# A change to a kernel

A Trainium2 kernel in Tile. Each change is traced through the code before it is run; then its result is given, and at the end why.

## The inputs

From the reference program:

~~~python
kernel_name = 'mk_cond_resid_d1_seqx_r2_324d77'
_drawn_inputs = setup_inputs
def setup_inputs(seed: int=0):
    np.random.seed(seed)
    _w = jnp.asarray
    def _rec_inputs():
        import jax
        import jax.numpy as jnp
        _rk = jax.random.key(seed)
        x = 7.22e-05 + 1 * jax.random.normal(jax.random.fold_in(_rk, 1), (16, 512, 1024), jnp.float32)
        _lenS = 512 - jax.random.randint(jax.random.fold_in(_rk, 7), (16,), 0, max(1, 512 // 4) + 1, jnp.int32)
        _lenS2 = 512 - jax.random.randint(jax.random.fold_in(_rk, 8), (16,), 0, max(1, 512 // 4) + 1, jnp.int32)
        cond_2048 = jax.random.bernoulli(jax.random.fold_in(_rk, 11), 0.5063, (16, 1024)).astype(jnp.float32)
        return (x, cond_2048)
    x, cond_2048 = _rec_inputs()
    def _L0_cond_setup():
        import jax, jax.numpy as jnp
        import numpy as np
        NH = 8
        NEG = -1e+30
        key = jax.random.key(seed)
        k1, k2, k3, k4 = jax.random.split(key, 4)
        B, D, T = (4, 512, 1024)
        x = jax.random.normal(k1, (B, D, T), dtype=jnp.float32)
        mask = jax.random.randint(k2, (B, T), 0, 2).astype(jnp.float32)
        lim = float(np.sqrt(6.0 / (D + D)))
        Wq = jax.random.uniform(k3, (D, D), dtype=jnp.float32, minval=-lim, maxval=lim)
        Wo = jax.random.uniform(k4, (D, D), dtype=jnp.float32, minval=-lim, maxval=lim)
        return {'x': x, 'mask': mask, 'Wq': Wq, 'Wo': Wo}
    _L0_cond_all = _L0_cond_setup()
    _L0_cond_in = {k: v for k, v in _L0_cond_all.items() if k in ('Wq', 'Wo')}
    del _L0_cond_all
    return {'x': x, 'cond_2048': cond_2048, 'L0_cond_Wq': _L0_cond_in['Wq'], 'L0_cond_Wo': _L0_cond_in['Wo']}
def setup_inputs(seed=0):
    import zlib
    import numpy as np
    out = dict(_drawn_inputs(seed))
    spreads = {}
    factors = {}
    for name, (base, spread) in spreads.items():
        noise = np.random.default_rng([zlib.crc32(name.encode()), seed]).standard_normal(out[name].shape)
        drawn = base * np.exp(spread * noise) if base else spread * noise
        out[name] = jnp.asarray(drawn.astype(out[name].dtype))
    for name, factor in factors.items():
        out[name] = (out[name] * factor).astype(out[name].dtype)
    return out
~~~

## The kernel

This version passes the check below. Parts that the changes do not touch are left out, as marked.

~~~python
from contextlib import ExitStack, contextmanager
import numpy as np
import concourse.bacc as bacc
import concourse.bass as bass
import concourse.tile as tile
from concourse import mybir
from concourse.bass_utils import run_bass_kernel_spmd
from concourse.masks import make_identity
F32 = mybir.dt.float32
F32R = mybir.dt.float32r
F16 = mybir.dt.float16
I32 = mybir.dt.int32
AF = mybir.ActivationFunctionType
ALU = mybir.AluOpType
AX = mybir.AxisListType
PS = bass.MemoryType.PSUM
P = 128
D = 512
T = 1024
H = 8
DK = 64
NP = H // 2
DC = D // P
TB = T // P
SCALE = 0.125
NEG = -1.0e30
C = 544
CT = C - 512
CQ = C + 2
# ... lines 30 to 34 left out
SX = 256.0
SW = 4096.0
XMAX = 32768.0
WMAX = 16384.0
HPO = 300
FIRST = {544: 40, 528: 54, 512: 0}
class Fast:
    def __init__(self, ctx, tc, x, x_nat, mask_t, wq_t, wo_t, out):
# ... lines 43 to 49 stand in the diff
        self.one = pool("one", 1)
        self.dram = pool("dram", 8, space=bass.MemoryType.DRAM)
        self.ps_m = pool("ps_m", 2, space=PS)
        self.begun = ExitStack()
        self.ps_0 = self.begun.enter_context(tc.tile_pool(name="ps_0", bufs=2, space=PS))
        self.ps_w = self.begun.enter_context(tc.tile_pool(name="ps_w", bufs=1, space=PS))
        self.context_out, self.left, self.read, self.spots, self.spot_reads = None, [], [], False, []
        self.main = lambda: pool("ps_s", 1, space=PS).tile([P, 6, 512], F32, tag="s", name="pss")
        self.st = {}
# ... lines 59 to 64 left out
        self.src = {"q": wq_t, "o": wo_t}
        self.setup(mask_t)
    def sb(self, shape, dt, tag, bufs=1):
        return self.one.tile(shape, dt, tag=tag, bufs=bufs, name=tag)
    def pm(self, shape):
        return self.ps_m.tile(shape, F32, tag="m", name="pm")
    def setup(self, mask_t):
        nc, const = self.nc, self.const
        B = self.B
        fixed = self.fixed = lambda name, shape, dt=F32: const.tile(shape, dt, name=name)
        self.mt = fixed("mt", [P, B, TB])
        nc.sync.dma_start(out=self.mt, in_=mask_t)
        self.tri = fixed("tri", [P, P], F16)
        nc.vector.memset(self.tri, 1.0)
        nc.gpsimd.affine_select(out=self.tri, in_=self.tri, pattern=[[1, P]], compare_op=ALU.is_gt, fill=0.0,
                                base=0, channel_multiplier=-1)
        self.on16 = fixed("on16", [P, P], F16)
        nc.vector.memset(self.on16, 1.0)
        def iota(name, shape, pattern, base=0, mult=0, dt=F32):
            t = fixed(name, shape, dt)
            nc.gpsimd.iota(t, pattern=pattern, base=base, channel_multiplier=mult,
                           allow_small_or_imprecise_dtypes=True)
            return t
        self.tok = iota("tok", [P, TB], [[P, TB]], 0, 1)
        self.kk = iota("kk", [P, NB - 1], [[P, NB - 1]], P, 0)
        self.ionb = iota("ionb", [P, NB], [[1, NB]], 0, 0)
        self.io128 = iota("io128", [P, P], [[1, P]], 0, 0, F16)
        self.ident = fixed("ident", [P, P])
        make_identity(nc, self.ident)
        self.slot5 = iota("slot5", [P, 5], [[P, 5]], 0, 1)
        self.row = iota("row", [P, C - NMIN], [[1, C - NMIN]], NMIN, 0)
        self.n = fixed("n", [P, B])
        self.lo = fixed("lo", [P, B, TB], F16)
        self.oht = fixed("oht", [P, B, TB, NB], F16)
        self.hit = fixed("hit", [P, B, 5])
# ... lines 100 to 114 stand in the diff
        nc.vector.tensor_reduce(self.quad, self.ident.rearrange("p (r t) -> p r t", r=HG), AX.X, ALU.add)
# ... lines 116 to 122 stand in the diff
            nc.gpsimd.memset(t, 0.0)
        self.two = fixed("two", [P, DK], F16)
        nc.vector.tensor_tensor(self.two, self.ident[:, :DK], self.ident[:, DK:], ALU.add)
        self.big = fixed("big", [P, self.B + 2 * DC])
        self.par = fixed("par", [P, 2])
        nc.vector.tensor_tensor(self.par, self.quad[:, 0:2], self.quad[:, 2:4], ALU.add)
        self.low = fixed("low", [P, 1])
        nc.vector.tensor_reduce(self.low, self.ident.rearrange("p (r k t) -> p k r t", r=HG, k=2)[:, 1], AX.XY, ALU.add)
        self.sign = fixed("sign", [P, 1])
        nc.vector.tensor_scalar(self.sign, self.low, -2.0, 1.0, ALU.mult, ALU.add)
    def load(self, name, c, half=None, after=None):
        if name not in self.w:
            self.w[name] = tuple(self.fixed("w" + name + k, [P, DC, D], F16) for k in "hl")
        cols = slice(0, D) if half is None else slice(half * D // 2, (half + 1) * D // 2)
        raw = self.sb([P, D], F32, "xa", 13)[:, cols]
        self.once(self.nc.sync.dma_start(out=raw, in_=self.src[name][c * P:(c + 1) * P, cols]), after)
        self.raw[name, c, half] = raw, cols
    def split(self, name, c, half=None):
        nc = self.nc
        raw, cols = self.raw[name, c, half]
        hi, lo = (w[:, c, cols] for w in self.w[name])
# ... lines 144 to 152 stand in the diff
        key = self.sb([P, B], F32, "sc", 3)
# ... lines 154 to 190 stand in the diff
        NC = B * TB
        bs = slice(b0, b1)
        n = self.n[:, bs]
        mb, mh = self.act
        pr = self.pm([P, B, TB])
        nc.tensor.matmul(pr, lhsT=self.tri, rhs=mh, start=True, stop=False)
        for s in range(1, TB):
            nc.tensor.matmul(pr[:, :, s:], lhsT=self.on16, rhs=mh[:, :, :TB - s], start=False, stop=(s == TB - 1))
        pn = self.pm([P, B])
        for j in range(TB):
            self.pe = nc.tensor.matmul(pn, lhsT=self.on16, rhs=mh[:, :, j], start=(j == 0), stop=(j == TB - 1)).ins
        nc.vector.tensor_copy(n, pn)
        base = self.sb([P, B, TB], F32, "sc", 3)
        nc.vector.tensor_tensor(base, self.tok.unsqueeze(1).broadcast_to([P, B, TB]), pr, ALU.subtract)
        nc.vector.tensor_tensor(base, base, n.unsqueeze(2).broadcast_to([P, B, TB]), ALU.add)
        slot = self.sb([P, NC], F32, "sc", 3)
        s3 = slot.rearrange("p (b j) -> p b j", j=TB)
        nc.vector.tensor_tensor(s3, pr, base, ALU.subtract)
        nc.vector.tensor_tensor(s3, s3, mb, ALU.mult)
        nc.vector.tensor_tensor(s3, s3, base, ALU.add)
        far = self.sb([P, NC], F32, "tmp", 2)
        kept = self.kept[b0]
        nc.vector.tensor_scalar(far, slot, float(kept), float(5 * P - kept), ALU.is_ge, ALU.mult)
        nc.vector.tensor_tensor(slot, slot, far, ALU.add)
        ge = self.sb([P, NC, NB - 1], F16, "c", 4)
        nc.vector.tensor_tensor(ge, slot.unsqueeze(2).broadcast_to([P, NC, NB - 1]),
                                self.kk.unsqueeze(1).broadcast_to([P, NC, NB - 1]), ALU.is_ge)
        hi = self.sb([P, NC], F32, "tmp", 2)
        nc.vector.tensor_reduce(hi, ge, AX.X, ALU.add)
        nc.vector.scalar_tensor_tensor(self.lo[:, bs].rearrange("p b j -> p (b j)"), hi, -float(P), slot, ALU.mult, ALU.add)
        oh = self.sb([P, NC, NB], F16, "c", 4)
        nc.vector.tensor_tensor(oh, hi.unsqueeze(2).broadcast_to([P, NC, NB]),
                                self.ionb.unsqueeze(1).broadcast_to([P, NC, NB]), ALU.is_equal)
        for b in range(B):
            nc.vector.tensor_tensor(self.oht[:, b0 + b], oh[:, b * TB:(b + 1) * TB, :],
                                    self.tok.unsqueeze(2).broadcast_to([P, TB, NB]), ALU.mult)
    def facts(self, b0, b1):
        self.facts_sums(b0, b1)
        self.facts_end(b0, b1)
    def facts_sums(self, b0, b1):
        nc = self.nc
        B = b1 - b0
        bs = slice(b0, b1)
        n, ok = self.n[:, bs], self.ok[:, bs]
        nc.vector.tensor_tensor(self.hit[:, bs], self.slot5.unsqueeze(1).broadcast_to([P, B, 5]),
                                n.unsqueeze(2).broadcast_to([P, B, 5]), ALU.is_lt)
        nc.vector.tensor_tensor(self.npad[:, bs], self.cap[:, bs], n, ALU.subtract)
        t = self.sb([P, B], F32, "sc", 3)
        nc.vector.tensor_scalar(ok, n, float(NMIN), None, ALU.is_ge)
        nc.vector.tensor_tensor(t, n, self.cap[:, bs], ALU.is_le)
        nc.vector.tensor_tensor(ok, ok, t, ALU.mult)
        mb = self.sb([P, B, TB], F32, "sc", 3)
        nc.vector.tensor_scalar(mb, self.mt[:, bs], 0.5, None, ALU.is_gt)
        nc.vector.tensor_tensor(mb, self.mt[:, bs], mb, ALU.is_equal)
        e = self.sb([P, B], F32, "sc", 3)
        nc.vector.tensor_reduce(e, mb, AX.X, ALU.add)
        eh = self.sb([P, B], F16, "eh")
        nc.vector.tensor_copy(eh, e)
        self.whole_masks = eh
    def facts_end(self, b0, b1):
        nc = self.nc
        B = b1 - b0
        ok = self.ok[:, b0:b1]
        t = self.sb([P, B], F32, "sc", 3)
        pe = self.pm([P, B])
        nc.tensor.matmul(pe, lhsT=self.on16, rhs=self.whole_masks, start=True, stop=True)
        nc.vector.tensor_scalar(t, pe, float(T), None, ALU.is_equal)
        nc.vector.tensor_tensor(ok, ok, t, ALU.mult)
    def hot(self, b):
        nc = self.nc
        ol = self.st[b]["ol"] = self.sb([P, TB, P], F16, "tmp", 2)
        lo = self.lo[:, b]
        nc.vector.tensor_tensor(ol, self.io128.unsqueeze(1).broadcast_to([P, TB, P]),
                                lo.unsqueeze(2).broadcast_to([P, TB, P]), ALU.is_equal)
    def index(self, b):
        nc = self.nc
        s = self.st[b]
        ol = s["ol"]
        pi = self.spot(NB)
# ... lines 270 to 276 stand in the diff
            group = self.group[b]
            if b == group[-1] and self.kept[b] > 512:
                s["tails"] = self.sb([P, 1], I32, "tails", 3)
                for k, o in enumerate(group):
                    nc.vector.tensor_copy(s["tails"][k * CT:(k + 1) * CT], self.st[o]["idx"][:CT, 4:5])
            s["hr"] = self.sb([P, C - NMIN], F32, "hr", 2)
            A = s["A"] = self.wide[b]
            s["hr"] = s["hr"][:, :A - NMIN]
            nc.vector.tensor_scalar(s["hr"], self.row[:, :A - NMIN], self.n[:, b:b + 1], None, ALU.is_lt)
            s["nh"] = self.sb([P, C - NMIN], F32, "nh", 3)[:, :A - NMIN]
            nc.vector.tensor_scalar(s["nh"], self.row[:, :A - NMIN], self.n[:, b:b + 1], None, ALU.is_ge)
    @contextmanager
    def behind(self, *ins):
        with ExitStack() as st:
            for i in ins:
                st.enter_context(self.tc.issue_after(i))
            yield
    def once(self, dma, after):
        if after is not None:
            self.tc.add_manual_dep(dma.ins, after.name,
                                   mybir.DependencyInfo(mybir.DependencyClass.Sync, mybir.DependencyReason.DATA),
                                   reason="other transfers come first")
    def warm(self, n):
        t = self.ps_w.tile([P, 4, P], F32, tag="av", name="warm")
        with self.behind(self.pe):
            for _ in range(n):
                self.nc.tensor.matmul(t, lhsT=self.on16, rhs=self.on16.unsqueeze(1).broadcast_to([P, 4, P]), start=True, stop=True)
# ... lines 304 to 316 left out
    def post(self, transfer, before=None, urgent=True):
# ... lines 318 to 338 left out
    def rows(self, idx, tile):
        n = idx.shape[0]
        with self.behind(*self.pool):
            dma = self.nc.gpsimd.indirect_dma_start(out=tile[:n], out_offset=None, in_=self.x,
                                                    in_offset=bass.IndirectOffsetOnAxis(ap=idx, axis=0))
        self.once(dma, self.beat)
# ... lines 345 to 348 left out
    def gather_now(self, b, j):
        s = self.st[b]
        if j < 4:
            s["xa"].append(self.rows(s["idx"][:, j:j + 1], self.sb([P, D], F32, "xa", 13)))
        else:
# ... lines 354 to 364 stand in the diff
        with self.behind(*self.exp):
# ... lines 366 to 373 stand in the diff
        self.st[b]["xm"].append(t)
    def xsplit(self, dst, src, scaled=False):
        nc = self.nc
        with self.tc.high_priority(offset=HPO):
            if scaled:
                nc.vector.tensor_copy(self.xh[dst], src)
                self.xs = nc.vector.tensor_tensor(self.xl[dst], src, self.xh[dst], ALU.subtract).ins
            else:
                nc.scalar.activation(self.xh[dst], src, AF.Copy, scale=SX)
                self.xs = nc.vector.scalar_tensor_tensor(self.xl[dst], src, SX, self.xh[dst], ALU.mult, ALU.subtract).ins
    def range_x(self, b, c):
# ... lines 385 to 391 stand in the diff
        k = self.B + DC * "qo".index(name) + c
        self.nc.vector.tensor_reduce(self.big[:, k:k + 1], self.w[name][0][:, c, :], AX.X, ALU.max, apply_absolute_value=True)
    def ranges(self):
        nc, B = self.nc, self.B
        ok = self.sb([P, B + 2 * DC], F16, "okr")
# ... lines 397 to 401 left out
        nc.vector.tensor_reduce(least, pe, AX.X, ALU.min)
        nc.vector.tensor_scalar(least, least, float(P), None, ALU.is_equal)
        nc.vector.tensor_scalar(self.ok, self.ok, least, None, ALU.mult)
    def xt(self, b, k):
        nc, s = self.nc, self.st[b]
        A = s["A"]
        n = P if k < 4 else A - 512
        if n:
            x = s["xa"][k] if k < 4 else s["xt"]
            if b == 0:
                pt = self.ps_0.tile([P, 2, D], F32, tag="s", name="pss")[:, 0, :DC * n].rearrange("p (c n) -> p c n", c=DC)
            else:
                pt = self.pm([P, DC, n])
            for c in range(DC):
                self.pe = nc.tensor.transpose(pt[:, c, :], x[:n, c * P:(c + 1) * P], self.ident[:n, :n]).ins
# ... lines 417 to 433 stand in the diff
            s["q"] = self.sb([P, DC, CQ], F32, "q")
        A = s["A"]
        cols = slice(0, A // 2) if g == 0 else slice(A // 2, A + 2)
        pq = self.pm([P, A // 2 + 2])[:, :cols.stop - cols.start]
        wh, wl = self.w["q"]
        k = 0
        for c in range(DC):
            for w, xx in ((wh, self.xh), (wh, self.xl), (wl, self.xh)):
                self.beat = nc.tensor.matmul(pq, lhsT=w[:, c, e * P:(e + 1) * P], rhs=xx[:, c, cols],
                                             start=(k == 0), stop=(k == 3 * DC - 1)).ins
                k += 1
        with self.tc.high_priority(offset=HPO):
            nc.scalar.activation(s["q"][:, e, cols], pq, AF.Copy, scale=1.0 / (SX * SW))
# ... lines 447 to 452 stand in the diff
        q = s["q"][:, e, :A]
        full = self.sb([P, 3, C], F16, "hl", 2)
        hl = full[:, :, :A]
        nc.vector.tensor_copy(hl[:, 0, :], q)
        nc.vector.tensor_tensor(hl[:, 1, :], q, hl[:, 0, :], ALU.subtract)
        self.last_hl = nc.vector.tensor_copy(hl[:, 2, :], hl[:, 0, :]).ins
        S = C if A > 512 else A
# ... lines 460 to 462 left out
        xx = self.sb([P, 4, C], F16, "xx", 5)[:, :, :S]
        def spread():
            lo, up = slice(0, DK), slice(DK, P)
# ... lines 466 to 471 left out
    def squares(self, v, dst, act=False, first=False):
        nc = self.nc
        sq = self.sb([P, H, DK], F32, "tmp", 2)[:, :v.shape[1]]
        if act:
            i = nc.scalar.activation(sq, v, AF.Square).ins
            if first:
                self.exp = [i]
        else:
            nc.vector.tensor_tensor(sq, v, v, ALU.mult)
        nc.vector.tensor_reduce(dst, sq, AX.X, ALU.add)
    def value(self, b, e):
        nc, s = self.nc, self.st[b]
        if e == 0:
            s["sd"] = self.sb([P, DC, H], F32, "sd")
        pv = self.pm([P, 4, P])
        for k in range(4):
            if b == 0:
                nc.tensor.transpose(pv[:, k, :], s["q"][:, e, k * P:(k + 1) * P], self.ident)
            else:
                for h in range(2):
                    nc.tensor.matmul(pv[:, k, h * DK:(h + 1) * DK], lhsT=s["xx"][e][:, 2 * h, k * P:(k + 1) * P],
                                     rhs=self.two, start=True, stop=True)
        v = self.sb([P, 4, P], F32, "v", 6)
        with self.tc.high_priority(offset=HPO):
            nc.scalar.copy(v, pv)
        s["v"].append(v)
        self.squares(v.rearrange("p k (h d) -> p (k h) d", h=2), s["sd"][:, e, :], e < 2 if b == 0 else e == 0, b == 0)
    def tail_copy(self, b, g):
# ... lines 500 to 502 left out
        self.nc.scalar.copy(self.qt.rearrange("p k r t -> p k (r t)").rearrange("p k (r t) -> p k r t", t=n),
                            s["q"][:, 2 * g:2 * g + 2, 512:512 + n].unsqueeze(2).broadcast_to([P, 2, r, n]))
    def value_tail(self, b, g):
# ... lines 506 to 543 left out
        with self.tc.high_priority(offset=HPO):
# ... lines 545 to 549 left out
        s["at"] = self.spotted(nc.tensor.matmul(pb, lhsT=m.broadcast_to([P, P]), rhs=self.ident[:, :HG], start=True, stop=True)).ins
        nm = self.sb([P, HG + 1], F32, "nm", 4)
        with self.tc.high_priority(offset=HPO):
# ... lines 553 to 567 left out
    def means(self, b):
        nc, s = self.nc, self.st[b]
        s["mq"] = self.sb([P, DC], F32, "mq", 3)
        nc.vector.tensor_scalar(s["mq"], s["q"][:, :, s["A"]], SX, None, ALU.mult)
    def tail_scores(self, b, p):
        nc, s = self.nc, self.st[b]
        A = s["A"]
# ... lines 575 to 599 left out
    def scores(self, b, p, u):
        nc, s = self.nc, self.st[b]
        A = s["A"]
# ... lines 603 to 607 left out
        first = FIRST[A]
# ... lines 609 to 612 left out
        for j, (k, i, at) in enumerate(places):
# ... lines 614 to 640 left out
        for j in (3, 0, 1, 2):
            k, i, at = places[j]
# ... lines 643 to 649 left out
    def attend(self, b, p, after=None):
        nc, s = self.nc, self.st[b]
        A = s["A"]
# ... lines 653 to 655 left out
        first = []
        exps = self.left if after else []
        for g in (1, 0):
            cols = slice(g * CH, (g + 1) * CH)
            for i in range(3, -1, -1):
                for k in (1, 0):
# ... lines 662 to 667 left out
                    first = first or [mm.ins]
        self.pend = b, p, pav, exps
        self.spot_reads = []
    def attend_tail(self):
# ... lines 672 to 674 left out
        A = s["A"]
# ... lines 676 to 683 left out
        with self.tc.high_priority(offset=HPO):
# ... lines 685 to 689 left out
    def recip_sums(self, b, p):
        nc, s = self.nc, self.st[b]
        hs, g = slice(2 * p, 2 * p + 2), p // 2
# ... lines 693 to 695 left out
        nc.vector.tensor_tensor(m[:, :, :4], s["z"][:, hs, :],
                                corr[:, p % 2 * 2:p % 2 * 2 + 2].unsqueeze(2).broadcast_to([P, 2, 4]), ALU.subtract)
        n = s["A"] - 512
        for h in range(2 if n else 0):
            q = (2 * p + h) % HG
            rows = slice(q * CT, q * CT + n)
            nc.vector.tensor_tensor(m[:n, h, 4:5], s["zt"][rows, g:g + 1], corr[rows, HG:], ALU.subtract)
        nc.vector.tensor_scalar(r, r, 1e-35, 1.0 / SX, ALU.max, ALU.mult)
        nc.vector.reciprocal(r, r)
        nc.vector.tensor_tensor(m, m, self.hit[:, b, :].unsqueeze(1).broadcast_to([P, 2, 5]), ALU.mult)
    def recip_rows(self, b, p):
# ... lines 707 to 713 left out
        with self.tc.high_priority(offset=HPO):
# ... lines 715 to 717 left out
        A = s["A"]
        rb = self.sb([P, C], F32, "rb", 2)[:, :A]
        for k in range(2):
            nc.sync.dma_start(out=rb[k * DK:(k + 1) * DK, :], in_=rd[5 * k:5 * k + 5, :].rearrange("k t -> (k t)")[:A]
                              .unsqueeze(0).broadcast_to([DK, A]))
        s.setdefault("rb", {})[p] = rb
    def norm_part(self, b, p, cols):
        nc, s = self.nc, self.st[b]
        c = s["c"][p][:, cols]
        self.once(nc.vector.tensor_tensor(c, c, s["rb"][p][:, cols], ALU.mult), self.beat)
        n = max(cols.start, NMIN)
        if n < cols.stop:
            t = s["c"][p][:, n:cols.stop]
            nc.vector.scalar_tensor_tensor(t, s["nh"][:, n - NMIN:cols.stop - NMIN], s["mq"][:, p:p + 1], t, ALU.mult, ALU.add)
        ch, cl = s["ch"][:, p, cols], s["cl"][:, p, cols]
        nc.vector.tensor_copy(ch, c)
        nc.vector.tensor_tensor(cl, c, ch, ALU.subtract)
    def norm(self, b, p):
# ... lines 736 to 739 left out
        if p == 0:
            s["ch"] = self.sb([P, NP, 512], F16, "ch", 2) if b < self.B - 1 else self.xh[:, :, :512]
            s["cl"] = self.sb([P, NP, 512], F16, "cl", 2) if b < self.B - 1 else self.xl[:, :, :512]
            if self.kept[b] > 512:
                if k == 0:
# ... lines 745 to 756 stand in the diff
        nc.vector.scalar_tensor_tensor(c[:, NMIN:A], s["nh"], s["mq"][:, p:p + 1], c[:, NMIN:A], ALU.mult, ALU.add)
        ch, cl = s["ch"][:, p, :], s["cl"][:, p, :]
        nc.vector.tensor_copy(ch, c[:, :512])
        nc.vector.tensor_tensor(cl, c[:, :512], ch, ALU.subtract)
        if self.kept[b] > 512:
# ... lines 762 to 764 left out
    def product(self, ch, cl, cols, po=None, es=range(DC)):
        nc = self.nc
        if po is None:
            po = self.pm([P, D])
        wh, wl = self.w["o"]
        for e in es:
            for k, (a, w) in enumerate(((ch, wh), (ch, wl), (cl, wh))):
# ... lines 772 to 775 left out
    def plus(self, x, po):
        return self.nc.vector.scalar_tensor_tensor(x, po, 1.0 / (SX * SW), x, ALU.mult, ALU.add).ins
    def project(self, b, i, *part):
        s = self.st[b]
        po = self.product(s["ch"], s["cl"], slice(i * P, (i + 1) * P), *part)
        x = s["xa"][i]
        with self.tc.high_priority(offset=HPO):
# ... lines 783 to 788 left out
    def late_now(self, b, j, tag, bufs):
        s = self.st[b]
        idx = s["tails"][:len(self.group[b]) * CT] if j == 4 else s["idx"][:P if j < 8 else T - self.kept[b] - 3 * P, j:j + 1]
        s.setdefault("xi", {})[j] = self.rows(idx, self.sb([P, D], F32, tag, bufs)), idx
    def project_tail(self, b, *part):
# ... lines 794 to 797 left out
        po = self.product(*s["ct"], slice(0, m), *part)
        if m > n:
            us = self.sb([P, D], F32, "tmp", 2)
            nc.scalar.activation(us[n:m], po[n:m], AF.Copy, scale=1.0 / (SX * SW))
# ... lines 802 to 805 left out
    def project_means(self, b):
# ... lines 807 to 809 left out
        m = self.sb([P, 2, NP, n], F16, "um")
        for k, o in enumerate(group):
            mq = self.st[o]["mq"]
            nc.vector.tensor_copy(m[:, 0, :, k], mq)
            nc.vector.tensor_tensor(m[:, 1, :, k], mq, m[:, 0, :, k], ALU.subtract)
        po = self.product(m[:, 0], m[:, 1], slice(0, n))
        us = self.sb([P, D], F32, "tmp", 2)
        nc.scalar.activation(us[:n], po[:n], AF.Copy, scale=1.0 / (SX * SW))
# ... lines 818 to 821 left out
        for k, row in enumerate(rows):
# ... lines 823 to 826 left out
    def rest(self, b, j):
        s = self.st[b]
        def add():
# ... lines 830 to 838 left out
    def scatter_now(self, idx, x):
# ... lines 840 to 842 left out
        self.once(dma, self.beat)
        i = dma.ins
        self.tc.declare_no_dep(i, group="scatter", reason="the slots of all batches are different rows")
# ... lines 846 to 848 left out
    def last(self, b):
# ... lines 850 to 858 left out
        chunk = lambda i: slice(i * P, (i + 1) * P)
        self.recip_sums(b, 3)
        self.product(s["ch"], s["cl"], chunk(0), pos[0], range(2))
# ... lines 862 to 864 left out
        self.product(s["ch"], s["cl"], chunk(0), pos[0], range(2, 3))
        for i in (1, 2):
            self.product(s["ch"], s["cl"], chunk(i), pos[i], range(3))
        self.product(s["ch"], s["cl"], chunk(3), pos[3], range(1))
        half = s["A"] // 2
        self.norm_part(b, 3, slice(0, half))
        self.read = []
        for i in (0, 1):
            self.project(b, i, pos[i], range(3, DC))
        self.norm_part(b, 3, slice(half, 2 * half))
        self.product(s["ch"], s["cl"], chunk(3), pos[3], range(1, 3))
        for i in (2, 3):
            self.project(b, i, pos[i], range(3, DC))
    def run(self, flag):
        B = self.B
        L = lambda f, *a: lambda: f(*a)
        S = [(p, i) for p in range(NP) for i in range(4)]
# ... lines 882 to 884 left out
        def xt(n):
            return [(0.45, L(self.xt, n, c)) for c in range(4)] + [(0.25, L(self.xt, n, 4))]
        def query(n, e, g):
            u = [(1.37, L(self.query, n, e, g))]
            return u + [(0, L(self.qsplit, n, e))] if g else u
        def value(n, e):
            return [(0.45, L(self.value, n, e))]
# ... lines 892 to 898 left out
            for k, b in enumerate(g):
                self.group[b] = g
                rests.setdefault(min(e + 1 + (k if e < B - 3 else k // 2), B - 1), []).append(b)
            tails[e + 1] = e
        for b in range(2):
# ... lines 904 to 915 stand in the diff
        for k in range(2 * DC):
            self.sum_half(0, k)
# ... lines 918 to 925 stand in the diff
            self.xt(0, k)
            self.warm(2)
        for c in range(DC):
            self.load("q", c, 1, self.pe)
        def index1():
            with self.behind(self.last_xs):
                self.hot(1)
                self.index(1)
        g1 = [(0, L(self.gather, 1, j)) for j in range(5)]
        def rest1():
            with self.behind(self.last_xx):
                for k in range(DC, 2 * DC):
                    self.load_half(1, k)
        def shift0():
            with self.tc.high_priority(offset=HPO):
                self.shift(0, 0)
        first = query(0, 0, 0) + xt(0)[3:] + [(0, L(self.facts, 0, 2))] + query(0, 1, 0) + query(0, 0, 1)
# ... lines 943 to 949 stand in the diff
        with self.behind(self.st[0]["top"]):
            for _, f in query(0, 1, 1)[1:] + query(0, 2, 1)[1:]:
                f()
        first_top = self.st[0]["top"]
        self.begun.close()
        self.ps = self.main()
        def apart(f, *a):
            def run():
                with self.behind(first_top):
                    f(*a)
# ... lines 960 to 970 stand in the diff
        todo, carry = [], []
        if True:
            stack = ExitStack()
            for b in range(B + 1):
                o, n = b - 1, b + 1
                if b == 1:
                    self.spots = True
                    stack.enter_context(self.tc.manual_schedule(engines={mybir.EngineType.PE}))
# ... lines 979 to 993 left out
                vt = lambda o, g: [(0.25, L(self.value_tail, o, g))] if self.wide[o] > 512 else []
                pk, tp, bt = ((lambda o, g, f=f, c=c: [(c, L(f, o, g))]) for f, c in ((self.peaks, 0), (self.top, 0.1), (self.bottom, 0.1)))
                new = [g for g in groups if b == g[0] - 2], [g for g in groups if b == g[0] - 1]
                if n < B:
                    q, x, v = (lambda e, g: query(n, e, g)), xt(n)[2 if b == 0 else 0:], (lambda e: [(0.25, L(self.value, n, e))])
                    tc, tv = ((lambda g, f=f, c=c: [(c, L(f, n, g))]) for f, c in ((self.tail_copy, 0), (self.value_tail, 0.25)))
                    rng = [(0, L(self.range_x, n, c)) for c in range(DC)]
                    ahead = b + 2 < B
                    hot, index = ([(c, L(f, b + 2))] if ahead else [] for f, c in ((self.hot, 0), (self.index, 0.2)))
                    take = [(0, L(self.gather, b + 2, j)) for j in range(5 if self.wide[b + 2] > 512 else 4)] if ahead else []
                    if self.wide[n] == 512:
                        tc = tv = lambda g: []
                    if b:
# ... lines 1007 to 1009 left out
                        plan = {(0, 0): sums + x[:2], (0, 1): x[2:4],
                                (3, 0): rows + x[4:] + q(0, 0) + second, (3, 1): carry + pre + q(0, 1),
                                (5, 1): value(b, 3) + vt(b, 1) + pk(b, 1), (6, 0): post,
                                (7, 0): third + q(1, 0), (7, 1): q(1, 1) + tp(b, 1) + P_(0) + bt(b, 1), (8, 0): tc(0) + v(0) + end + rng[:2],
                                (10, 0): tv(0) + tail + q(2, 0), (11, 0): hot + rng[2:],
                                (12, 0): q(2, 1), (12, 1): index + P_(1) + v(1), (13, 0): take[:3],
                                (14, 1): rest + pk(n, 0), (16, 0): P_(2) + take[3:], (16, 1): q(3, 0) + tp(n, 0) + q(3, 1),
                                (17, 0): bt(n, 0) + v(2) + tc(1) + [(0, L(self.means, n))]}
                        carry = P_(3)
                    else:
                        m = sums + x + pk(b, 1)
                        for g in new[0]:
                            m += [(0, permute), (0, L(self.active, *g))]
# ... lines 1023 to 1025 left out
                        m += hot + q(1, 0) + q(1, 1) + tc(0) + v(0) + index + take
                        m += rng[:2] + tv(0) + rng[2:] + q(2, 0) + v(1)
                        m += q(2, 1) + pk(n, 0) + tp(n, 0) + q(3, 0) + bt(n, 0)
                        m += q(3, 1) + v(2) + tc(1) + [(0, L(self.means, n))]
                    if b == 0:
                        k = next(k for k, (c, f) in enumerate(m) if f is index[0][1])
                        for c in range(DC):
                            m.insert(k + 1 + 3 * c, (0, L(self.split, "o", c)))
                else:
# ... lines 1035 to 1040 left out
                    plan = {(0, 0): sums, (1, 1): second, (3, 0): rows + carry + value(b, 3) + pk(b, 1),
# ... lines 1042 to 1045 left out
                if b == 0:
                    m = begin + m
                if b + 2 < B:
                    self.start(b + 2)
                    for c in range(DC):
                        at = 3 * c + (0 if b else 4)
                        free.setdefault(at, []).append(L(self.load_all, b + 2, c, None if b else first_top))
                        free.setdefault(at + 4, []).append(L(self.sum_half, b + 2, c))
# ... lines 1054 to 1056 left out
                share = [(0, 0) if i is None else ((0, 0.3), (0.4, 0.4), (1.3, 1.3), (1.2, 1.2))[i] for _, i in S]
# ... lines 1058 to 1071 left out
                for st, (p, i) in enumerate(S):
# ... lines 1073 to 1075 left out
                    if i is not None and i % 2 == 0:
                        self.scores(b, p, i // 2)
                    fill(st, 0)
                    if i == 0:
                        for f in todo:
                            f(self.last_xt if p == 0 and b + 1 < B else self.beat)
                        if p % 2 == 0 and (b or p) and self.wide[b] > 512:
                            self.tail_scores(b, p // 2)
# ... lines 1084 to 1090 stand in the diff
                    fill(st, 1)
                    if i == 3:
                        todo.append(lambda after=None, b=b, p=p: self.attend(b, p, after))
                        if p < 3:
                            free.setdefault(st + 1, []).append(L(self.recip_sums, b, p))
# ... lines 1096 to 1101 left out
        self.nc.vector.tensor_reduce(bad, self.ok[0:1, :], AX.X, ALU.add)
        self.nc.vector.tensor_scalar(flag, bad, -1.0, float(B), ALU.mult, ALU.add)
def general_batch(tc, pools, consts, b, x, mask, out):
# ... lines 1105 to 1107 left out
    bs = bass.ds(b, 1)
    xt = big.tile([P, TB, D], F32, name="g_xt")
    nc.sync.dma_start(out=xt, in_=x[bs].rearrange("o (j p) d -> p (o j) d", p=P))
    cm = big.tile([P, T], F32, name="g_cm")
    nc.scalar.dma_start(out=cm, in_=mask[bs].broadcast_to([P, T]))
# ... lines 1113 to 1115 left out
    neg = big.tile([P, T], F32, name="g_neg")
    nc.vector.tensor_scalar(neg, cm, -1.0, -NEG, ALU.add, ALU.mult)
    xT = big.tile([P, DC, T], F32, name="g_xT")
    for c in range(DC):
        for g in range(2):
            pt = ps_t.tile([P, 4, P], F32, name="g_pt")
            for k in range(4):
                nc.tensor.transpose(pt[:, k, :], xt[:, 4 * g + k, c * P:(c + 1) * P], ident)
            nc.vector.tensor_copy(xT[:, c, g * 512:(g + 1) * 512], pt.rearrange("p k t -> p (k t)"))
    qT = big.tile([P, DC, T], F32, name="g_qT")
# ... lines 1126 to 1138 left out
    for i in range(TB):
        ctx = wrk.tile([P, D], F32, name="g_ctx")
        for h in range(H):
            r0, e = (h % 2) * DK, h // 2
            ps = ps_s.tile([P, T], F32, name="g_ps")
# ... lines 1144 to 1146 left out
            lg = wrk.tile([P, T], F32, name="g_lg")
            nc.vector.scalar_tensor_tensor(lg, ps, SCALE, cm, ALU.mult, ALU.mult)
            nc.vector.tensor_tensor(lg, lg, neg, ALU.add)
            nc.vector.tensor_scalar(lg, lg, rm[:, i:i + 1], None, ALU.mult)
# ... lines 1151 to 1198 left out
def attention_kernel(tc, x, x_nat, mask_t, mask, wq_t, wo_t, out):
    nc = tc.nc
    B = x.shape[0] // T
    with tc.tile_pool(name="flag", bufs=1) as fp:
# ... lines 1203 to 1207 left out
        with tc.If(bad > 0):
            first = nc.vector.memset(flag, 0)
            for i in fast.scatters:
                tc.add_manual_dep(first.ins, i.name, mybir.DependencyInfo(mybir.DependencyClass.Sync, mybir.DependencyReason.DATA),
# ... lines 1212 to 1214 left out
    B = x.shape[0]
# ... lines 1216 to 1231 left out
    B, d, t = x.shape
    return np.ascontiguousarray(np.transpose(r.results[0]["y_out"].reshape(B, t, d), (0, 2, 1)))
~~~

## The check

Each version is built for the chip and then run in the instruction-level simulator with its race detector on. The run must end, and the outputs must be finite and agree with the reference within bounds. A version can fail by a data race, a semaphore race, a deadlock, NaN or inf, wrong values, a read of memory that it has not written, or a refusal by the build. The simulator fills memory that was never written with NaN and refuses most reads of bytes that still belong to an earlier tile. Tile gives a tile its slot at its first write; tiles of one tag take their slots in the order in which the code first writes them, while other ready work may be reordered; a deadlock over slots is found when the kernel is built.

## Change 1, to the kernel above

~~~diff
--- before.py
+++ after.py
@@ -43,7 +43,7 @@
         self.tc, self.nc = tc, tc.nc
         self.x, self.x_nat, self.out = x, x_nat, out
         self.B = B = x.shape[0] // T
-        self.wide = [C if b < 5 else 528 if b < B - 2 else 512 for b in range(B)]
+        self.wide = [512 if b in (0, B - 2, B - 1) else C if b < 5 else 528 for b in range(B)]
         self.kept = [C if b < B - 2 else 512 for b in range(B)]
         pool = lambda name, bufs, **k: ctx.enter_context(tc.tile_pool(name=name, bufs=bufs, **k))
         self.const = pool("const", 1)
@@ -100,15 +100,19 @@
         self.npad = fixed("npad", [P, B])
         self.ok = fixed("ok", [P, B])
         self.cap = fixed("cap", [P, B])
-        for a in sorted(set(self.wide)):
-            k = self.wide.index(a)
-            nc.gpsimd.memset(self.cap[:, k:k + self.wide.count(a)], float(a))
-        self.later16 = fixed("later16", [P, B - 2, TB], F16)
-        self.at16 = fixed("at16", [P, B - 2, B - 2], F16)
-        self.base = fixed("base", [P, B - 2])
-        self.first_row = fixed("first_row", [1, B - 2], I32)
+        nc.gpsimd.memset(self.cap, float(C))
+        for a in (528, 512):
+            nc.gpsimd.memset(self.cap[:, self.wide.index(a, 1):], float(a))
+        nc.gpsimd.memset(self.cap[:, 0:1], float(self.wide[0]))
+        self.given16 = fixed("given16", [P, B, TB], F16)
+        self.act16 = fixed("act16", [P, B, TB], F16)
+        self.rank = fixed("rank", [P, B])
+        self.base = fixed("base", [P, B])
+        self.first_row = fixed("first_row", [1, B], I32)
         self.qt = fixed("qt", [P, 2, HG, CT])
-        self.number = iota("number", [P, B - 2], [[1, B - 2]], 2, 0)
+        self.number = iota("number", [P, B], [[1, B]], 0, 0)
+        self.place = iota("place", [P, B], [[1, B]], -1, 0)
+        nc.gpsimd.memset(self.place[:, 0:1], float(B - 1))
     def setup2(self):
         nc, fixed = self.nc, self.fixed
         self.quad = fixed("quad", [P, HG])
@@ -116,7 +120,7 @@
         self.xh = fixed("xh", [P, DC, CQ], F16)
         self.xl = fixed("xl", [P, DC, CQ], F16)
         for t in (self.xh, self.xl):
-            nc.gpsimd.memset(t[:, :, C + 1:], 0.0)
+            nc.gpsimd.memset(t[:, :, self.wide[0]:self.wide[0] + 2], 0.0)
         self.rcol = [fixed("rcol%d" % k, [P, P]) for k in range(2)]
         self.smcol = [fixed("smcol%d" % k, [P, P]) for k in range(2)]
         for t in self.rcol + self.smcol:
@@ -144,9 +148,9 @@
         nc.scalar.activation(hi, raw, AF.Copy, scale=SW)
         nc.vector.scalar_tensor_tensor(lo, raw, SW, hi, ALU.mult, ALU.subtract)
     def order(self):
-        nc, B = self.nc, self.B - 2
-        mh = self.later16
-        nc.vector.tensor_scalar(mh, self.mt[:, 2:], 0.5, None, ALU.is_gt)
+        nc, B = self.nc, self.B
+        mh = self.given16
+        nc.vector.tensor_scalar(mh, self.mt, 0.5, None, ALU.is_gt)
         pn = self.pm([P, B])
         for j in range(TB):
             nc.tensor.matmul(pn, lhsT=self.on16, rhs=mh[:, :, j], start=(j == 0), stop=(j == TB - 1))
@@ -154,37 +158,29 @@
         nc.vector.scalar_tensor_tensor(key, pn, 32.0, self.number, ALU.mult, ALU.add)
         more = self.sb([P, B, B], F16, "c", 4)
         nc.vector.tensor_tensor(more, key.unsqueeze(1).broadcast_to([P, B, B]), key.unsqueeze(2).broadcast_to([P, B, B]), ALU.is_gt)
-        rank = self.sb([P, B], F32, "sc", 3)
-        nc.vector.tensor_reduce(rank, more, AX.X, ALU.add)
-        nc.vector.tensor_scalar(rank, rank, 2.0, None, ALU.add)
-        at = self.at16
-        nc.vector.tensor_tensor(at, rank.unsqueeze(1).broadcast_to([P, B, B]), self.number.unsqueeze(2).broadcast_to([P, B, B]),
+        nc.vector.tensor_reduce(self.rank, more, AX.X, ALU.add)
+    def permute(self, b0, b1):
+        nc, B, n = self.nc, self.B, b1 - b0
+        at, mh = self.sb([P, n, B], F16, "c", 4), self.given16
+        self.at16 = at
+        nc.vector.tensor_tensor(at, self.rank.unsqueeze(1).broadcast_to([P, n, B]), self.place[:, b0:b1].unsqueeze(2).broadcast_to([P, n, B]),
                                 ALU.is_equal)
-        who = self.sb([P, B, B], F16, "c", 4)
-        nc.vector.tensor_tensor(who, at, self.number.unsqueeze(1).broadcast_to([P, B, B]), ALU.mult)
-        nc.vector.tensor_reduce(self.base, who, AX.X, ALU.add)
-        nc.vector.tensor_copy(self.first_row, self.base[0:1, :])
-        nc.vector.tensor_scalar(self.base, self.base, float(T), None, ALU.mult)
-    def permute(self):
-        nc, B = self.nc, self.B - 2
-        at, mh = self.at16, self.later16
-        each = self.sb([P, B, TB, B], F16, "ch", 2)
-        nc.vector.tensor_tensor(each, at.unsqueeze(2).broadcast_to([P, B, TB, B]),
-                                mh.rearrange("p b j -> p j b").unsqueeze(1).broadcast_to([P, B, TB, B]), ALU.mult)
+        each = self.sb([P, n, TB, B], F16, "ch", 2)
+        nc.vector.tensor_tensor(each, at.unsqueeze(2).broadcast_to([P, n, TB, B]),
+                                mh.rearrange("p b j -> p j b").unsqueeze(1).broadcast_to([P, n, TB, B]), ALU.mult)
         with nc.allow_low_precision(reason="one of the terms is 0 or 1, the others are 0"):
-            nc.vector.tensor_reduce(self.later16, each, AX.X, ALU.add)
+            nc.vector.tensor_reduce(self.act16[:, b0:b1], each, AX.X, ALU.add)
+    def sources(self, b0, b1):
+        nc, B, n = self.nc, self.B, b1 - b0
+        who = self.sb([P, n, B], F16, "c", 4)
+        base = self.base[:, b0:b1]
+        nc.vector.tensor_tensor(who, self.at16, self.number.unsqueeze(1).broadcast_to([P, n, B]), ALU.mult)
+        nc.vector.tensor_reduce(base, who, AX.X, ALU.add)
+        nc.vector.tensor_copy(self.first_row[:, b0:b1], base[0:1, :])
+        nc.vector.tensor_scalar(base, base, float(T), None, ALU.mult)
     def active(self, b0, b1):
-        nc = self.nc
-        if b0:
-            mh = self.later16[:, b0 - 2:b1 - 2]
-            self.act = mh, mh
-            return
-        B = b1 - b0
-        mb = self.sb([P, B, TB], F32, "sc", 3)
-        nc.vector.tensor_scalar(mb, self.mt[:, b0:b1], 0.5, None, ALU.is_gt)
-        mh = self.sb([P, B, TB], F16, "mh")
-        nc.vector.tensor_copy(mh, mb)
-        self.act = mb, mh
+        mh = self.act16[:, b0:b1]
+        self.act = mh, mh
     def slots(self, b0, b1):
         nc = self.nc
         B = b1 - b0
@@ -270,7 +266,7 @@
         for j in range(TB):
             self.pe = self.spotted(nc.tensor.matmul(pi, lhsT=ol[:, j, :], rhs=self.oht[:, b, j, :], start=(j == 0), stop=(j == TB - 1))).ins
         s["idx"] = self.sb([P, NB], I32, "idx", 7)
-        base = float(b * T) if b < 2 else self.base[:, b - 2:b - 1]
+        base = self.base[:, b:b + 1]
         i = s["at"] = nc.vector.tensor_scalar(s["idx"], pi, base, None, ALU.add).ins
         self.spot_reads += [i] * self.spots
         with self.behind(i):
@@ -354,11 +350,17 @@
             s["xt"] = self.rows(s["idx"][:s["A"] - 512, 4:5], self.sb([P, D], F32, "xt"))
     def start(self, b):
         s = self.st[b] = {"xa": [], "xx": [], "v": [], "c": [], "nm": [], "corr": [], "xm": []}
-        s["ms2"] = self.sb([P, 2 * DC], F32, "ms2", 2)
+        s["ms2"] = self.sb([P, 2 * DC], F32, "ms2", 3)
+    def source(self, b):
+        self.st[b]["row"] = self.nc.values_load(self.first_row[0:1, b:b + 1], engines=[mybir.EngineType.SP], min_val=0,
+                                                max_val=self.B - 1, skip_runtime_bounds_check_because="a rank's batch is one of all")
     def load_half(self, b, k, after=None):
         c, h = k // 2, k % 2
+        if k == 0:
+            self.source(b)
         t = self.sb([P, T // 2], F32, *((("xm", 2), ("ub", 3), ("xi", 8), ("xi", 8))[k // 2 if b < 2 else 0]))
-        self.once(self.nc.sync.dma_start(out=t, in_=self.x_nat[b, c * P:(c + 1) * P, h * T // 2:(h + 1) * T // 2]), after)
+        src = self.x_nat[bass.ds(self.st[b]["row"], 1), c * P:(c + 1) * P, h * T // 2:(h + 1) * T // 2].rearrange("o p t -> (o p) t")
+        self.once(self.nc.sync.dma_start(out=t, in_=src), after)
         self.st[b]["xm"].append(t)
     def sum_half(self, b, k):
         s = self.st[b]
@@ -366,8 +368,7 @@
             self.nc.scalar.activation(s["xm"][k], s["xm"][k], AF.Copy, accum_out=s["ms2"][:, k:k + 1])
     def load_all(self, b, c, after=None):
         if c == 0:
-            self.st[b]["row"] = self.nc.values_load(self.first_row[0:1, b - 2:b - 1], engines=[mybir.EngineType.SP], min_val=0,
-                                                    max_val=self.B - 1, skip_runtime_bounds_check_because="a rank's batch is one of all")
+            self.source(b)
         t = self.sb([P, T], F32, "xm", 2)
         src = self.x_nat[bass.ds(self.st[b]["row"], 1), c * P:(c + 1) * P, :].rearrange("o p t -> (o p) t")
         self.once(self.nc.sync.dma_start(out=t, in_=src), after)
@@ -385,7 +386,7 @@
         nc, s = self.nc, self.st[b]
         if c == 0:
             s["top4"] = self.sb([P, DC], F32, "top4", 2)
-        nc.vector.tensor_reduce(s["top4"][:, c:c + 1], self.xh[:, c, :s["A"] + 1], AX.X, ALU.max, apply_absolute_value=True)
+        nc.vector.tensor_reduce(s["top4"][:, c:c + 1], self.xh[:, c, :s["A"] + 1 + (b == 1)], AX.X, ALU.max, apply_absolute_value=True)
         if c == DC - 1:
             nc.vector.tensor_reduce(self.big[:, b:b + 1], s["top4"], AX.X, ALU.max)
     def range_w(self, name, c):
@@ -417,17 +418,17 @@
             self.last_xt = self.pe
             self.xsplit((slice(None), slice(None), slice(k * P, k * P + n)), pt)
             self.last_xs = self.xs
-        if k == 4:
-            if b and A < self.wide[b - 1]:
+        if k == 4 and b:
+            if b == 2 or b > 2 and A < self.wide[b - 1]:
                 for t in (self.xh, self.xl):
                     nc.gpsimd.memset(t[:, :, A + 1:A + 2], 0.0)
-            ms = self.sb([P, DC], F32, "ms", 2)
-            m = s["ms2"].rearrange("p (c h) -> p c h", h=2)
-            if b < 2:
-                with self.behind(s["at"]):
+            for o, col in ((0, A + 1), (1, A)) if b == 1 else ((b, A),):
+                ms = self.sb([P, DC], F32, "ms", 2)
+                m = self.st[o]["ms2"].rearrange("p (c h) -> p c h", h=2)
+                if b == 1:
                     nc.vector.tensor_tensor(ms, m[:, :, 0], m[:, :, 1], ALU.add)
-            nc.vector.tensor_scalar(ms, ms if b < 2 else s["ms2"][:, :DC], SX / T, None, ALU.mult)
-            self.xsplit((slice(None), slice(None), A), ms, True)
+                nc.vector.tensor_scalar(ms, ms if b == 1 else self.st[o]["ms2"][:, :DC], SX / T, None, ALU.mult)
+                self.xsplit((slice(None), slice(None), col), ms, True)
     def query(self, b, e, g):
         nc, s = self.nc, self.st[b]
         if e == 0 and g == 0:
@@ -447,6 +448,12 @@
         if g:
             q = s["q"][:, e, NMIN:A]
             nc.vector.tensor_tensor(q, q, s["hr"], ALU.mult)
+            if b == 1:
+                o = self.st[0]
+                if e == 0:
+                    o["mq"] = self.sb([P, DC], F32, "mq", 3)
+                nc.vector.tensor_scalar(o["mq"][:, e:e + 1], s["q"][:, e, A + 1:A + 2], SX, None, ALU.mult)
+                o["mqs"] = e + 1
     def qsplit(self, b, e):
         nc, s = self.nc, self.st[b]
         A = s["A"]
@@ -745,12 +752,15 @@
                     s["ct"] = self.sb([P, NP, P], F16, "cth"), self.sb([P, NP, P], F16, "ctl")
                 else:
                     s["ct"] = self.st[b - 1]["ct"]
+        if p == (0 if b else NP - 1) and self.kept[b] > 512:
+                assert b or s["mqs"] == DC
                 th, tl = s["ct"]
                 k += len(group) * CT
                 nc.vector.tensor_copy(th[:, :, k], s["mq"])
                 nc.vector.tensor_tensor(tl[:, :, k], s["mq"], th[:, :, k], ALU.subtract)
         A = s["A"]
         c = s["c"][p]
+        assert b or s["mqs"] > p
         if A < self.kept[b]:
             nc.vector.tensor_copy(c[:, A:], s["mq"][:, p:p + 1].broadcast_to([P, C - A]))
         self.once(nc.vector.tensor_tensor(c[:, :A], c[:, :A], s["rb"][p], ALU.mult), self.beat)
@@ -904,12 +914,16 @@
             self.start(b)
         for c in range(DC):
             self.load("q", c, 0)
+        with self.tc.high_priority(offset=HPO):
+            self.order()
+            self.permute(0, 2)
         self.active(0, 2)
         self.slots(0, 2)
+        self.sources(0, 2)
         self.warm(9)
         self.hot(0)
         self.index(0)
-        for j in range(5):
+        for j in range(4):
             self.gather(0, j)
         for k in range(2 * DC):
             self.load_half(0, k)
@@ -918,8 +932,6 @@
         with self.behind(self.st[0]["at"]):
             for c in range(DC):
                 self.split("q", c, 0)
-            with self.tc.high_priority(offset=HPO):
-                self.order()
             self.setup2()
         self.warm(14)
         for k in range(3):
@@ -943,7 +955,7 @@
         first += [(0, index1)] + value(0, 0) + g1[:1] + query(0, 1, 1)[:1] + g1[1:2]
         first += [(0, L(self.split, "q", c, 1)) for c in range(DC)]
         first += [(0, lambda k=k: self.load_half(1, k, self.last_xt)) for k in range(DC)] + [(0, rest1)]
-        first += value(0, 1) + [(0, L(self.tail_copy, 0, 0)), (0, L(self.value_tail, 0, 0))] + query(0, 2, 0) + g1[2:3] + query(0, 2, 1)[:1] + g1[3:4]
+        first += value(0, 1) + query(0, 2, 0) + g1[2:3] + query(0, 2, 1)[:1] + g1[3:4]
         first += [(0, L(self.sum_half, 1, k)) for k in range(3)] + [(0, shift0)]
         for _, f in first:
             f()
@@ -960,11 +972,11 @@
             return run
         def permute():
             with self.behind(self.last_hl):
-                self.permute()
+                self.permute(2, B)
+                self.sources(2, B)
         self.paced = True
         begin = g1[4:] + [(1.5, lambda: None)] + query(0, 3, 0) + value(0, 2) + query(0, 3, 1)
-        begin += [(0, L(self.tail_copy, 0, 1)), (0, L(self.means, 0))] + xt(1)[:2] + value(0, 3)
-        begin += [(0.25, L(self.value_tail, 0, 1))]
+        begin += xt(1)[:2] + value(0, 3)
         begin += [(0, L(self.load, "o", c, None, first_top)) for c in range(DC)]
         begin += [(0, apart(self.range_x, 0, c)) for c in range(DC)]
         groups = [(2, 4), (4, 8), (8, 11), (11, B - 2), (B - 2, B)]
@@ -1084,7 +1096,7 @@
                         if todo:
                             self.attend_tail()
                         todo = []
-                    if b == 0 and p == 0 and i == 2:
+                    if b == 0 and p == 0 and i == 2 and self.wide[b] > 512:
                         self.tail_scores(b, 0)
                     for _ in range(1 + (i in (0, 2, 3)) if b < B - 2 else -(-len(self.urgent + self.spare) // (N - st))):
                         self.issue()
~~~

### Trace

1. Hunks in order, B = 16.
 - `wide`: slot 0 goes from 544 to 512. `kept[0]` stays 544.
 - `setup`: `cap` is filled by ranges. New fixed tiles are `given16`, `act16`, `rank`, `place`. `base`, `first_row` and `number` grow to 16 columns.
 - `setup2`: columns 512 and 513 of `xh`/`xl` are zeroed instead of 545.
 - `order`/`permute`/`sources`: `first_row` and `base` leave `order` and are now written by `sources(b0, b1)`. Tags "c" (4) and "ch" (2) are used.
 - `active`, `index`: every slot uses the permuted mask and `base`.
 - `start`: `ms2` has 3 buffers. `source` is new, called by `load_half` and `load_all`.
 - `range_x`, `xt`, query tail: slot 0's mean rides in column 545 of slot 1.
 - `norm`: the mean column of `ct` moves to p = 3 for slot 0, with asserts on `mqs`.
 - `run`: `order`, `permute(0, 2)`, `sources(0, 2)` come early, and `permute(2, B)`, `sources(2, B)` sit in the item `permute`. The tail calls of slot 0 go away.

2. `cap`: all are 544, then `wide.index(528, 1)` = 5 puts 528 in 5..15, `wide.index(512, 1)` = 14 puts 512 in 14..15, and column 0 gets 512. This equals `wide`.

3. Ranking. `key` = 32·count + number stays below 2^24 and is distinct, so ranks are 0..15. `place` is iota −1..14 with column 0 overwritten by 15, so slot 0 takes the fewest active tokens and slot b takes rank b−1. Each row of `at` holds a single one. A count above a cap clears `ok`, and `tc.If(bad > 0)` takes the general route.

4. Does `at16` survive until `sources(0, 2)`? Tag "c" is first written as more, at, ge, oh, who. The fifth needs only the slot of `more`, already reduced into `rank`. `at` keeps its own slot. For `permute(2, B)`, `sources` follows at once. `each` is 14·8·16·2 = 3584 bytes, under the 4·512·2 = 4096 bytes of "ch". Both close.

5. Slot 0 query: g = 1 reads columns 256..513, and 512..513 are zeroed by `t[:, :, self.wide[0]:self.wide[0] + 2]`. `xt(0, 4)` has n = 0 and `k == 4 and b` is false, so nothing indexes the absent `s["xt"]`. `gather(0, 4)` is dropped too, by `range(4)`.

6. Slot 1: A = 544, with g = 1 over columns 272..545. `xt(1, 4)` writes 512..543, then 545 from `st[0]` and 544 from `st[1]`. `CQ` = 546 holds them. `ms2` of 0, 1 and 2 live together in 3 buffers. Slot 2 zeroes 545 again. The mean of slot 0 is `s["q"][:, e, A + 1:A + 2]`, outside the `hr` product. The values are right.

7. `norm(0, p)` needs `mqs > p`. The calls of `norm` are in lines left out, so whether an assert fires cannot be seen. The `ct` column waits for p = 3, by when `mqs == DC` is demanded. `c[:, 512:544]` is filled by the broadcast under `if A < self.kept[b]`.

8. Operands: `sources` and `permute` use only SBUF tiles on VectorE. The F16 reduction of ones and zeros is inside `allow_low_precision`. `idx` reads PSUM once, plus a [P, 1] fp32 scalar. Legal.

9. Who writes `first_row` before each `values_load`? Slots 0 and 1: `sources(0, 2)` is traced before `load_half(0, 0)`, and `load_half(1, 0)` is later still. Those columns are good. Slots 2 and up: the only writer is `self.sources(2, B)`, inside the `permute` item of b = 0. Formerly `order` wrote all of `first_row` before the main loop, so position did not matter.

10. The first reader is `free.setdefault(at, []).append(L(self.load_all, b + 2, c, ...))`. For b = 0, c = 0, `at` = 3·0 + 4 = 4, so `load_all(2, 0)` runs at stage 4 and calls `self.source(2)`, reading `first_row[0:1, 2:3]`.

11. When is `permute` reached? For b = 0 the list is `begin + m`. Costs in `begin`: 1.5 + 1.37 + 0.45 + 1.37 + 0.9 + 0.45 = 6.04. Then `sums` (cost not printed), `x` = xt(1)[2:] = 0.45 + 0.45 + 0.25 = 1.15, and `pk` 0. `permute` stands behind at least 7.19. The share per p is 0.3 + 0.8 + 2.6 + 2.4 = 6.1, and entries with i None give 0. Taken as absolute, stage 4 opens with at most 6.1 spent: 6.1 < 7.19. Taken as proportional, the printed items of b = 0 total about 19.8, so a quarter is 4.9, near `xt(1, 0)`. The three remaining `xt(1)` items still lie between. The fill loop itself is left out, so this rests on the printed costs and shares.

12. Can a dependency repair the order? Tile orders accesses by the traced program: a read traced before the write gives a write-after-read edge, so the SP load would come first. Nothing else writes column 2: `sources(0, 2)` covers 0..1 and `first_row` has no memset. The register would be loaded from bytes never written. The `min_val`/`max_val` bounds carry a skip of the runtime check, so they do not help. Slots 3 and up are loaded from b = 1 on, after `sources(2, B)`.

13. Other places. `load_half`'s slice with `bass.ds(row, 1)` has the form of `load_all`. SP's wait for `first_row[0:2]` stands behind the mask load and the q loads it needs, so no cycle appears. `tail_scores(0, ·)` is guarded by `self.wide[b] > 512` in both places. `tail_copy(1, 0)` still fills `qt` for slot 1.

14. Weighing. The arithmetic of ranks, means and columns holds. The one ordering lost is that of `first_row[2]`: written by an item behind a cost of 7.19, read by a load pinned to stage 4. The hidden fill could still place it earlier, and a hidden `norm` call could trip an assert. The likeliest first failure is a read of never-written memory in `source(2)`.

Verdict before the run: it reads memory that it has not written, or goes out of bounds (chance of passing: 40 in 100).

### Result

The version read memory that it had not written, or went out of bounds.

~~~text
RuntimeError: Attempt to read data for sbuf tensor first_row_115 (id: 28) accessed memory that's uninitialized
~~~

## Trying a fix

Steps 9 to 12 found this fault: the message's `first_row_115` (id 28) is the tile `first_row`, read by `source(2)` before `sources(2, B)` is traced. The message names no column. The repair traces that writer ahead of the main loop.

~~~diff
--- before.py
+++ after.py
@@ -975,4 +975,5 @@
                 self.permute(2, B)
                 self.sources(2, B)
+        permute()
         self.paced = True
         begin = g1[4:] + [(1.5, lambda: None)] + query(0, 3, 0) + value(0, 2) + query(0, 3, 1)
@@ -1032,5 +1033,5 @@
                         m = sums + x + pk(b, 1)
                         for g in new[0]:
-                            m += [(0, permute), (0, L(self.active, *g))]
+                            m += [(0, L(self.active, *g))]
                         m += q(0, 0) + tp(b, 1) + bt(b, 1) + q(0, 1)
                         for g in new[0]:
~~~

Calling `permute()` once before the loop puts the write of columns 2 to 15 before every later `values_load`. `last_hl` already exists from `qsplit(0, 2)`, and the order within "ch" stays. New risk is the earlier use of "c" and the order on VectorE. The asserts passed, since the run began; wrong values or a race later in the run could still show. Chance of passing: 77 in 100.

The patched version passed the check.

The pass bears out that `first_row` lacked an early write; the patched version was not run on a chip. The patch cures the fault: the row is filled before the loop queues its readers. `sources(2, B)` reads the `at` that `permute(2, B)` makes, so the two move together. The product `each` and its reduction into `act16`, which `first_row` does not need, move along and give up their later place among the items of b = 0. That the late item lost to stage 4 rested on the left-out fill loop. No other printed place shows the slip.

## Why change 1 failed

Tile derives dependencies from the traced access history, so a read gets no edge from a write traced later. Before the change, `order` filled the whole row ahead of the main loop, which made the place of each reader harmless.

A chip would meet the fault too (not run): stale bytes would become a batch number for `bass.ds(self.st[b]["row"], 1)`, with the runtime bounds check skipped.

The trace in hindsight. Steps 9, 10 and 12 decided it, with step 11 for the order. Step 13 puts `first_row[0:2]` behind "the q loads it needs"; `order`, `permute` and `sources` need the mask load and constants, no q weights. Step 7 left the asserts of `norm` open: the failing version reached the simulator, so none fired while building. The patched version leaves them alone and passes, which also bears out the arithmetic of steps 2 to 6.

To carry over. When a change splits one early write of a table into parts and moves a part into a scheduled work item, find every reader of each column, including those queued by a separate list such as `free`, and check that the write is traced first.
